# A change to a kernel

A Trainium2 kernel in Tile. Each change is traced through the code before it is run; then its result is given, and at the end why.

## The inputs

From the reference program:

~~~python
kernel_name = 'mk_metaformer_d4_conv_nchw128_50a030'
~~~

The reference program's inputs, by name, type and shape:

~~~text
x: float32 [4, 128, 64, 64]
L0_conv_w_reduce: float32 [32, 128]
L0_conv_b_reduce: float32 [32]
L0_conv_w_span: float32 [392, 32]
L0_conv_b_span: float32 [392]
L0_ffn_W: float32 [128, 128]
L0_ffn_V: float32 [128, 128]
L0_ffn_gamma: float32 [128]
L0_ffn_beta: float32 [128]
L1_conv_w_off: float32 [18, 128, 3, 3]
L1_conv_b_off: float32 [18]
L1_conv_w_mod: float32 [9, 128, 3, 3]
L1_conv_b_mod: float32 [9]
L1_conv_weight: float32 [128, 128, 3, 3]
L1_conv_bias: float32 [128]
L1_ffn_gate_w: float32 [64, 128]
L1_ffn_gate_b: float32 [64]
L1_ffn_weight1: float32 [64, 129, 512]
L1_ffn_weight2: float32 [64, 513, 128]
L2_conv_reweight: float32 [124, 128, 3, 3]
L2_conv_conv_w: float32 [4, 128, 3, 3]
L2_ffn_gate_w: float32 [64, 128]
L2_ffn_gate_b: float32 [64]
L2_ffn_weight1: float32 [64, 129, 512]
L2_ffn_weight2: float32 [64, 513, 128]
L3_conv_w_qkv: float32 [384, 128]
L3_conv_w_out: float32 [128, 128]
L3_conv_b_out: float32 [128]
L3_ffn_router_w: float32 [128, 8]
L3_ffn_router_b: float32 [8]
L3_ffn_expert_w: float32 [8, 128, 128]
L3_ffn_expert_b: float32 [8, 128]
~~~

## The kernel

This version passes the check below. Parts that the changes do not touch are left out, as marked.

~~~python
from contextlib import ExitStack
from functools import partial
import concourse.bass as bass
import concourse.tile as tile
from concourse import mybir
from concourse.masks import make_identity
from concourse._compat import with_exitstack
F32 = mybir.dt.float32
BF16 = mybir.dt.bfloat16
I32 = mybir.dt.int32
U32 = mybir.dt.uint32
AF = mybir.ActivationFunctionType
# ... lines 13 to 17 left out
P = 128
B, H, W = 4, 64, 64
N = H * W
CH = 512
NCH = N // CH
ROWS = CH // W
NT = N // P
class Net:
# ... lines 26 to 41 left out
    def row_of_ones(self, n, j):
        return self.ident[0:n, j : j + 1].to_broadcast([n, P])
    def chunk(self, b, c):
        return self.xs[:, b, c * CH : (c + 1) * CH]
    def layernorm(self, batches, eps, dst, sb, ps, banks=2, deep=1):
        self.centred(batches, eps, dst, sb, ps, banks, deep)()
    def centred(self, batches, eps, dst, sb, ps, banks=2, deep=1):
# ... lines 49 to 53 left out
        for j, (b, c) in enumerate(todo):
# ... lines 55 to 58 left out
            sq = sb.tile([P, CH], F32, name="ln_sq", tag="ln_sq", bufs=4)
            nc.scalar.activation(sq, pd, AF.Square)
            squares.append(sq)
# ... lines 62 to 74 left out
        def scaled():
            for j, (b, c) in enumerate(todo):
                rows = slice(32 * (j % 4), 32 * (j % 4) + 32)
                own = 32 * (j % 4) + j // 4
                pb = ps.tile([P, CH], F32, name="ln_r", tag="pd", bufs=banks)
                nc.tensor.matmul(
                    pb,
                    self.ident[rows, own : own + 1].to_broadcast([32, P]),
# ... lines 83 to 87 left out
                nc.vector.tensor_mul(d, d, as_shape(pb, d))
        return scaled
    def normed(self, b, eps, dst, sb, bank):
# ... lines 91 to 102 left out
        for c in range(NCH):
# ... lines 104 to 107 left out
            sq = sb.tile([P, CH], F32, name="ln_sq", tag="ln_sq", bufs=6)
            nc.scalar.activation(as_shape(sq, d), d, AF.Square)
            squares.append(sq)
# ... lines 111 to 118 left out
        for c in range(NCH):
            rows = slice(32 * (c % 4), 32 * (c % 4) + 32)
            own = 32 * (c % 4) + c // 4
            pb = bank()
            nc.tensor.matmul(
                pb, self.ident[rows, own : own + 1].to_broadcast([32, P]), rstd[rows], start=True, stop=True
            )
            d = dst(c)
            nc.vector.tensor_mul(d, d, as_shape(pb, d))
            if c % 2:
                yield
    def normed_groups(self, n, eps, sb, bank, scaled, by_scalar):
        nc = self.nc
        PN = n * NCH
        ds, rstds = {}, {}
        def stat(p, j, pv, squares):
# ... lines 135 to 137 left out
            if by_scalar[p]:
                nc.scalar.copy(d, pd)
            else:
                nc.vector.tensor_copy(d, pd)
            sq = sb.tile([P, CH], F32, name="ln_sq", tag="ln_sq", bufs=6)
            nc.scalar.activation(sq, pd, AF.Square)
            squares.append(sq)
# ... lines 145 to 154 left out
        def scale(p, r):
            pbs = []
            for q in range(4):
                rows = slice(32 * q, 32 * q + 32)
                own = 32 * q + r
                pb = bank("pb")
                nc.tensor.matmul(
                    pb, self.ident[rows, own : own + 1].to_broadcast([32, P]), rstds[p][rows], start=True, stop=True
                )
                pbs.append(pb)
            for q, pb in enumerate(pbs):
                j = 4 * r + q
                scaled(n * p + j // NCH, j % NCH, ds.pop((p, j)), pb)
        for p in range(B // n):
# ... lines 169 to 179 left out
            rstds[p] = rstd
# ... lines 181 to 186 left out
def padded_pair(net, pool, pad, name, n=2):
    side = H + 2 * pad
    out = []
    for i in range(n):
# ... lines 191 to 193 left out
        out.append(t)
    return out
def involution(net):
    tc, nc, ins = net.tc, net.nc, net.ins
    K, DIL, PAD, CR = 7, 2, 6, 32
# ... lines 199 to 205 left out
    with ExitStack() as ctx:
        dram = ctx.enter_context(tc.tile_pool(name="inv_dram", bufs=1, space=bass.MemoryType.DRAM))
        image = dram.tile([B, P, SIDE * SIDE + EXTRA], F32, name="inv_image")
        reds = dram.tile([B, NCH // 4, P, CH], F32, name="inv_reds")
        held = ctx.enter_context(tc.tile_pool(name="inv_in", bufs=2))
# ... lines 211 to 216 left out
        def reading(band, seen, red):
# ... lines 218 to 220 left out
            for k in range(TAPS):
                rows = slice(k * CR, (k + 1) * CR)
# ... lines 223 to 233 left out
        with tc.tile_pool(name="inv_a", bufs=2) as sb, tc.tile_pool(name="inv_a_ps", bufs=2, space=PSUM) as ps:
# ... lines 235 to 249 left out
            for m in range(TAPS * 2):
                nc.sync.dma_start(
                    bias[m * 16 : (m + 1) * 16].rearrange("p u n -> p (u n)"),
                    ins["L0_conv_b_span"][m : m + 1, :].to_broadcast([16, UNITS * BLOCKS]),
                )
            def bank(tag="pd"):
                return ps.tile([P, CH], F32, name=f"inv_{tag}", tag=tag, bufs={"pd": 2, "pv": 1, "pb": 4, "pr": 1}[tag])
            def inside(b, c):
                row = rows[(b * NCH + c) % len(rows)]
                return row, row[:, :, PAD : PAD + W]
# ... lines 260 to 268 left out
            def scaled(b, c, d, pb):
# ... lines 270 to 273 left out
                row, to = inside(b, c)
                nc.vector.tensor_mul(to, as_shape(d, to), as_shape(pb, to))
                first = (PAD + c * ROWS) * SIDE
                nc.sync.dma_start(
                    image[b, :, first : first + ROWS * SIDE], row.rearrange("p r x -> p (r x)")
                )
            loaded.append(band_tiles())
            first_band = reading(0, *loaded[0])
            with tc.manual_schedule(engines=ORDERED):
# ... lines 283 to 285 left out
                loaded.append(load(1))
        sb = ctx.enter_context(tc.tile_pool(name="inv", bufs=2))
        ps = ctx.enter_context(tc.tile_pool(name="inv_ps", bufs=1, space=PSUM))
        wspan = wspan.rearrange("p (i f n m) -> p i f n m", i=K, f=2, n=BLOCKS)
        wtap = [sb.tile([P, K, BLOCKS, 2 * t, 16], F32, name=f"wtap{t}", bufs=1) for t in (4, 3)]
        for half, eng in enumerate((nc.vector, nc.gpsimd)):
            m = 2 * (TAPS - half)
            for blk in range(BLOCKS):
                eng.tensor_copy(
                    wtap[half][:, :, blk], wspan[:, :, half, blk, 0:m].unsqueeze(3).to_broadcast([P, K, m, 16])
# ... lines 296 to 301 left out
        def make(unit, seen, red, n):
# ... lines 303 to 306 left out
            for blk in pair:
                prods.append(sb.tile([P, 2, CH], F32, name="inv_prod", tag="inv_prod", bufs=10))
            for h in range(2):
                for blk, prod in zip(pair, prods):
                    pk = ps.tile([P, CH], F32, name="inv_pk", tag="pk", bufs=6)
                    rg = slice(CR * (2 * (blk % 2) + h), CR * (2 * (blk % 2) + h) + CR)
# ... lines 313 to 320 left out
                    by = bias[0:m, unit, blk : blk + 1]
                    if blk == 1 or (blk == 3 and h == 0):
                        nc.scalar.activation(prod[0:m, h], pk[0:m], AF.Identity, bias=by)
                        nc.gpsimd.tensor_mul(of, view, of)
                    else:
                        nc.vector.scalar_tensor_tensor(
                            out=of, in0=as_shape(pk[0:m], of), scalar=by, in1=view, op0=ALU.add, op1=ALU.mult
# ... lines 328 to 341 left out
        with tc.manual_schedule(engines=ORDERED):
            late = []
            for band in range(B * H // BAND):
# ... lines 345 to 355 left out
                if band + 2 < B * H // BAND:
                    loaded.append(load(band + 2))
            for work in late:
                add(*work)
def recurrence(net, beside):
# ... lines 361 to 365 left out
    with ExitStack() as ctx:
        sb = ctx.enter_context(tc.tile_pool(name="rnn", bufs=1))
# ... lines 368 to 392 left out
        def scaled(b, c, d, pb):
            to = xn[:, :, b, c * PART : (c + 1) * PART].rearrange("p t s -> p s t")
            nc.vector.tensor_mul(to, as_shape(d, to), as_shape(pb, to))
        with (
            tc.tile_pool(name="rnn_a", bufs=1) as sa,
            tc.tile_pool(name="rnn_a_ps", bufs=1, space=PSUM) as pa,
            tc.manual_schedule(engines=ORDERED),
        ):
            def bank(tag="pd"):
                return pa.tile([P, CH], F32, name=f"rnn_{tag}", tag=tag, bufs={"pd": 3, "pv": 1, "pb": 4}[tag])
            pt = bank("pb")
# ... lines 404 to 407 left out
            pt = bank("pb")
# ... lines 409 to 429 left out
        ps = ctx.enter_context(tc.tile_pool(name="rnn_ps", bufs=2, space=PSUM))
# ... lines 431 to 471 left out
class Sampling:
    HATS, PICKED = (3, 4), 7
    def __init__(self, net, one, dram):
# ... lines 475 to 477 left out
        self.kept = [dram.tile([NCH, P, CH], F32, name=f"dcn_kept{b}") for b in range(B)]
        self.all_idx = [dram.tile([NCH, P, 4 * KK], I32, name=f"dcn_all_idx{b}") for b in range(B)]
        self.all_w = [dram.tile([NCH, P, 16 * KK], F32, name=f"dcn_all_w{b}") for b in range(B)]
        self.tables = [dram.tile([SIDE * SIDE + 1, 2, P], F32, name=f"dcn_table{b}") for b in range(B)]
# ... lines 482 to 497 left out
        for axis in range(2):
            grid = one.tile([P, NT, KK], I32, name="dcn_grid", tag="dcn_grid")
            for half in range(2):
                p = slice(64 * half, 64 * half + 64)
# ... lines 502 to 508 left out
            self.grids.append(t)
# ... lines 510 to 516 left out
        for k in range(len(self.HATS)):
            j = k * self.PICKED
            nc.vector.tensor_copy(self.cols[:, k, :], picks[:, j : j + 1].to_broadcast([P, P]))
            for p in range(3):
                two = picks[:, j + 1 + 2 * p : j + 3 + 2 * p].unsqueeze(2).to_broadcast([P, 2, P // 2])
# ... lines 522 to 526 left out
        for half in range(2):
            p = slice(64 * half, 64 * half + 64)
# ... lines 529 to 546 left out
def recurrence_and_deformable(net):
    with ExitStack() as ctx:
        dram = ctx.enter_context(net.tc.tile_pool(name="dcn_dram", bufs=1, space=bass.MemoryType.DRAM))
        one = ctx.enter_context(net.tc.tile_pool(name="dcn_early", bufs=1))
        deformable(net, recurrence(net, lambda: Sampling(net, one, dram)))
def deformable(net, sampling):
# ... lines 553 to 560 left out
    BANKS = {"pt": 2, "out": 1, "pd": 1, "pv": 1, "by": 2}
# ... lines 562 to 564 left out
    with ExitStack() as ctx:
        one = ctx.enter_context(tc.tile_pool(name="dcn", bufs=1))
        sb = ctx.enter_context(tc.tile_pool(name="dcn_s", bufs=2))
        ps = ctx.enter_context(tc.tile_pool(name="dcn_ps", bufs=2, space=PSUM))
# ... lines 569 to 573 left out
        for i in range(2):
            t = one.tile([P, CH], BF16, name=f"dcn_rowt{i}", bufs=1)
            nc.gpsimd.memset(t, 0.0)
            rowts.append(t)
# ... lines 578 to 582 left out
        def plan(b):
            def bank(tag="pd" if b else "pt"):
                return ps.tile([P, CH], F32, name=f"dcn_{tag}", tag=tag, bufs=BANKS[tag])
            def inside(c):
                return xp[:, PAD + c * ROWS : PAD + (c + 1) * ROWS, PAD : PAD + W]
            half, rstds = range(NCH // 2), []
            def centred(c, squares):
# ... lines 590 to 595 left out
                sq = sb.tile([P, CH], F32, name="ln_sq", tag="ln_sq", bufs=4)
                nc.scalar.activation(as_shape(sq, d), d, AF.Square)
                squares.append(sq)
            def deviations(squares):
# ... lines 600 to 607 left out
                rstds.append(rstd)
                yield
            def inverted(h):
                for i in range(4):
                    part = rstds[h][:, i * P : (i + 1) * P]
# ... lines 613 to 615 left out
                for i in range(4):
                    nc.tensor.transpose(pt[:, i * P : (i + 1) * P], rstds[h][:, i * P : (i + 1) * P], net.ident)
# ... lines 618 to 623 left out
            def scaled(c):
                rows = slice(32 * (c % 4), 32 * (c % 4) + 32)
                pb = bank()
                nc.tensor.matmul(
                    pb,
                    net.ident[rows, rows.start : rows.start + 1].to_broadcast([32, P]),
                    rstds[c // 4][rows],
# ... lines 631 to 635 left out
                nc.vector.tensor_mul(d, d, as_shape(pb, d))
                yield
            xts = []
            def turned(c):
# ... lines 640 to 642 left out
                else:
                    nc.scalar.copy(xt[:, 0, :], xts[-1][:, ROWS, :])
                xts.append(xt)
                for r0 in range(0, ROWS, 4):
# ... lines 647 to 651 left out
                    nc.scalar.copy(xt[:, r0 + 1 : r0 + 5, :], pt)
# ... lines 653 to 730 left out
        def places(b, off):
            frac, row = [], new("row")
# ... lines 733 to 735 left out
            at = slice(H0, H0 + NH)
            for axis in range(2):
                pos, low, lowi, over = new("pos"), new("low"), new("lowi", I32), new("over")
                frac.append(new(f"frac{axis}"))
# ... lines 740 to 761 left out
                if axis == 0:
                    nc.vector.tensor_scalar(row, low, float(SIDE), float(SIDE + 1), op0=ALU.mult, op1=ALU.add)
                else:
                    nc.vector.tensor_add(row, row, low)
                yield
            idx = new("idx", I32)
            nc.vector.tensor_copy(idx, row)
# ... lines 769 to 776 left out
            nc.vector.tensor_tensor(
                rows_of, apart.to_broadcast(shape), sampling.steps[:, :, :, 1:].to_broadcast(shape), ALU.add
# ... lines 779 to 782 left out
            nc.vector.tensor_mul(rows_of, rows_of, mask[:, :, at].unsqueeze(3).to_broadcast(shape))
# ... lines 784 to 811 left out
        def taken(rows, idx, c, k, i):
# ... lines 813 to 821 left out
            by = near_w[:, c % 2, i : i + 2, k, :].unsqueeze(3).to_broadcast([P, 2, 4, P])
            nc.vector.tensor_mul(near, near, by)
# ... lines 824 to 839 left out
        def fold(b, tile, turned):
            pf = ps.tile([P, CH], F32, name="dcn_pf", tag="by", bufs=BANKS["by"])
# ... lines 842 to 846 left out
        def hats(b, c, po, pieces, turned):
            def picked(which):
                by = ps.tile([P, CH], F32, name="dcn_by", tag="by", bufs=BANKS["by"])
                nc.tensor.matmul(by, which, rowt, start=True, stop=True)
                return by
            def across(k):
                by = picked(sampling.cols[:, k, :])
                hx = hxs[k] = sb.tile([P, CH], F32, name="dcn_hx", tag="dcn_hx", bufs=NH)
                nc.scalar.activation(hx, by, AF.Abs, bias=sampling.steps[:, 0, 0, 0:1])
            def bent(k):
                nc.scalar.activation(hxs[k], hxs[k], AF.Relu, bias=sampling.ones, scale=-1.0)
            def weighted(k, p):
                by = bys.pop(0)
                sq = sqs[k, p] = sb.tile([P, CH], F32, name="dcn_square", tag="dcn_square", bufs=4)
                nc.vector.tensor_mul(sq, hxs[k], by)
            def sampled(k, p):
                sq = sqs.pop((k, p))
                for i in range(Q4):
                    tile = Q4 * c + i - 1 + p
                    if 0 <= tile < NT:
                        cols = slice(i * P, (i + 1) * P)
                        nc.tensor.matmul(
                            po[0][:, cols], folded[tile][:, k * P : (k + 1) * P], sq[:, cols], start=False, stop=False,
# ... lines 870 to 872 left out
            pr = ps.tile([P, CH], BF16, name="dcn_pr", tag="by", bufs=BANKS["by"])
# ... lines 874 to 879 left out
            nc.scalar.copy(rowt[0:n], pr[0:n])
# ... lines 881 to 887 left out
            bys.append(picked(sampling.lines[:, 0, 0, :]))
            yield
            for m, (k, p) in enumerate(todo):
                weighted(k, p)
                if m + 1 < len(todo):
                    k1, p1 = todo[m + 1]
                    bys.append(picked(sampling.lines[:, k1, p1, :]))
# ... lines 895 to 906 left out
        with tc.manual_schedule(engines=ORDERED):
# ... lines 908 to 916 left out
            def at(lag, do, *args):
                later.setdefault(n + lag, []).append(partial(do, *args))
            def turn_back(k, pt, po, b, c):
                st = sb.tile([P, CH], F32, name="dcn_st", tag="st")
                nc.scalar.copy(st, pt[0])
# ... lines 922 to 944 left out
            for b in range(B):
# ... lines 946 to 955 left out
                for c in range(NCH):
                    nc.vector.tensor_copy(near_w[:, c % 2], w[:, Q4 * c : Q4 * c + Q4])
                    po = {}
                    busy.append(hats(b, c, po, pieces, turned))
# ... lines 960 to 982 left out
def deformable_in_full(net, sampling):
    tc, nc = net.tc, net.nc
    KK, Q4 = 9, 4
    with (
        tc.tile_pool(name="dfull", bufs=2) as sb,
        tc.tile_pool(name="dfull_ps", bufs=2, space=PSUM) as ps,
    ):
        for b in range(B):
            table = sampling.squares(sampling.tables[b])
            with tc.For_i(0, NCH, 1) as c:
                idx = sb.tile([P, Q4, KK], I32, name="dfull_idx", tag="idx")
                w = sb.tile([P, Q4, KK, 4], F32, name="dfull_w", tag="w")
                x = sb.tile([P, CH], F32, name="dfull_x", tag="x")
                nc.sync.dma_start(
                    idx.rearrange("p t k -> p (t k)"),
                    sampling.all_idx[b][bass.ds(c, 1)].rearrange("o p j -> (o p) j"),
                )
                nc.sync.dma_start(
                    w.rearrange("p t k q -> p (t k q)"),
                    sampling.all_w[b][bass.ds(c, 1)].rearrange("o p j -> (o p) j"),
                )
                nc.sync.dma_start(x, sampling.kept[b][bass.ds(c, 1)].rearrange("o p t -> (o p) t"))
                po = ps.tile([P, CH], F32, name="dfull_out", tag="out")
                for k in range(KK):
                    pt = ps.tile([P, CH], F32, name="dfull_pt", tag="pt")
                    for i in range(Q4):
                        g = sb.tile([P, 4, P], F32, name="dfull_g", tag="g")
                        nc.gpsimd.indirect_dma_start(
                            out=g.rearrange("p q c -> p (q c)"),
                            out_offset=None,
                            in_=table,
                            in_offset=bass.IndirectOffsetOnAxis(ap=idx[:, i, k : k + 1], axis=0),
                        )
                        nc.vector.tensor_mul(g, g, w[:, i, k, :].unsqueeze(2).to_broadcast([P, 4, P]))
                        for q in range(4):
                            nc.tensor.matmul(
                                pt[:, i * P : (i + 1) * P],
                                g[:, q, :],
                                net.ident,
                                start=q == 0,
                                stop=q == 3,
                            )
                    st = sb.tile([P, CH], F32, name="dfull_st", tag="st")
                    nc.scalar.copy(st, pt)
                    nc.tensor.matmul(po, sampling.wk[:, k, :], st, start=k == 0, stop=k == KK - 1)
                nc.vector.scalar_tensor_tensor(
                    out=x, in0=po, scalar=sampling.bias, in1=x, op0=ALU.add, op1=ALU.add
                )
                nc.sync.dma_start(sampling.kept[b][bass.ds(c, 1)].rearrange("o p t -> (o p) t"), x)
            nc.sync.dma_start(as_chunks(net.xs[:, b, :]), sampling.kept[b].rearrange("c p t -> p c t"))
def expert_choice(net, layer):
    tc, nc, ins = net.tc, net.nc, net.ins
    E, D, HID = 64, P, 512
    NH = HID // P
    EG = 4
    GROUPS = E // EG
    CG = P // EG
    PAIRS = B // 2
    K, ROW = 8, P + 16
    EARLY, LATE = 4, 1
    GONE = -3.0e38
    w1, w2 = ins[f"L{layer}_ffn_weight1"], ins[f"L{layer}_ffn_weight2"]
# ... lines 1045 to 1050 stand in the diff
        nc.sync.dma_start(gate, ins[f"L{layer}_ffn_gate_w"])
        gbias = keep.tile([P, 1], F32, name="moe_gbias")
        b2 = keep.tile([P, D], F32, name="moe_b2")
        for i in range(2):
            nc.sync.dma_start(gbias[i * E : (i + 1) * E], ins[f"L{layer}_ffn_gate_b"])
            nc.sync.dma_start(b2[i * E : (i + 1) * E], w2[:, HID, :])
        b1 = keep.tile([E, HID], F32, name="moe_b1")
        nc.sync.dma_start(b1, w1[:, D, :])
        b1t = keep.tile([P, NH, E], F32, name="moe_b1t")
        pooled = keep.tile([P, E, B], F32, name="moe_pooled")
        FROM = E - EG
        back = keep.tile([P, PAIRS, FROM + P], F32, name="moe_back")
        nc.gpsimd.memset(back, 0.0)
        for b in range(B):
            at = FROM + E * (b % 2)
            nc.gpsimd.tensor_copy(back[:, b // 2, at : at + EG], net.ident[:, b:P:CG])
        chosen = [keep.tile([P, N], F32, name=f"moe_chosen{i}") for i in range(PAIRS)]
        totals = [keep.tile([P, 1], F32, name=f"moe_total{i}") for i in range(PAIRS)]
        cgate = keep.tile([D, E], F32, name="moe_cgate")
        behind = keep.tile([P, 1], F32, name="moe_behind")
        nc.gpsimd.memset(behind[0:E], 0.0)
        nc.gpsimd.memset(behind[E:P], float(N))
        tops = {}
        negs = [keep.tile([P, 1], F32, name=f"moe_neg{p}") for p in range(PAIRS)]
        def mark(p):
            lg = chosen[p]
            nc.vector.match_replace(out=lg, in_to_replace=tops[p], in_values=lg, imm_value=GONE)
        def choose(p, exps):
            lg = chosen[p]
            nc.vector.scalar_tensor_tensor(
                out=lg, in0=lg, scalar=GONE, in1=exps, op0=ALU.is_equal, op1=ALU.mult
            )
        def load(g):
            wp = early if g % (EARLY + LATE) < EARLY else late
            e0 = g * EG
            t1 = wp.tile([D, EG, HID], F32, name="moe_w1", tag="w1")
            nc.sync.dma_start(t1, w1[e0 : e0 + EG, 0:D, :].rearrange("e d h -> d e h"))
            t2 = wp.tile([P, EG, NH * D], F32, name="moe_w2", tag="w2")
            nc.sync.dma_start(t2, w2[e0 : e0 + EG, 0:HID, :].rearrange("e (p i) o -> p e (i o)", i=NH))
            return t1, t2
        weights = [load(g) for g in range(EARLY)]
        with (
            tc.tile_pool(name="moe_a", bufs=2) as sb,
            tc.tile_pool(name="moe_a_ps", bufs=3, space=PSUM) as ps,
            tc.manual_schedule(engines=ORDERED),
        ):
            def bank(tag, name):
                return ps.tile([P, CH], F32, name=f"moe_{name}", tag=tag, bufs={"a": 3, "b": 3}.get(tag, 1))
            stats = {}
            def stat(p, j):
                if j == 0:
                    stats[p] = (bank("pv", "pv"), [])
# ... lines 1103 to 1109 stand in the diff
                    variances(p, j // 4 - 1)
            def variances(p, r):
                pv, squares = stats[p]
                for q in range(4):
                    nc.tensor.matmul(
                        pv[32 * q : 32 * q + 32],
                        net.ewin[:, 31 - r : 63 - r],
                        squares[4 * r + q],
                        start=r == 0,
                        stop=r == 3,
                    )
            rstds, turned = {}, {}
            def scales(p):
                variances(p, 3)
                rstd = sb.tile([P, CH], F32, name="moe_rstd", tag="moe_rstd")
                nc.scalar.activation(rstd, stats[p][0], AF.Sqrt, bias=net.eps[1e-5])
                rstds[p] = rstd
            def inverted(p):
                nc.vector.reciprocal(rstds[p], rstds[p])
            def turn_scales(p):
                pt = bank("a", "pr")
                for k in range(4):
                    nc.tensor.transpose(pt[:, k * P : (k + 1) * P], rstds[p][:, k * P : (k + 1) * P], net.ident)
                turned[p] = sb.tile([P, 2, NCH, 4], F32, name="moe_turned", tag="moe_turned")
                nc.vector.tensor_copy(
# ... lines 1135 to 1154 stand in the diff
            for q in range(4):
                group = slice(32 * q, 32 * q + 32)
                for r in range(2):
                    for i in range(2):
                        at = 32 * q + 2 * i + r
                        nc.gpsimd.tensor_copy(
                            own[group, r, i * E : (i + 1) * E], net.ident[group, at : at + 1].to_broadcast([32, E])
                        )
            def rows(b, c):
                p, i = divmod(b, 2)
                pt = bank("b", "pt")
                for t in range(4):
                    tok = slice((4 * c + t) * P, (4 * c + t + 1) * P)
                    nc.tensor.transpose(pt[:, t * P : (t + 1) * P], net.xs[:, b, tok], net.ident)
                xt = xts[(b * NCH + c) % len(xts)]
                nc.scalar.copy(xt[:, :, 0:P], pt.rearrange("p (t d) -> p t d", d=P))
                nc.scalar.copy(xt[:, :, P], turned[p][:, i, c, :])
                first = i * N + c * CH
                nc.sync.dma_start(tables[p][first : first + CH, :].rearrange("(t p) r -> p t r", p=P), xt)
            places, shares, asked = {}, {}, {}
            def largest(p):
                top = keep.tile([P, K], F32, name=f"moe_top{p}")
                nc.vector.max(out=top, in_=chosen[p])
                tops[p] = top
                place = sb.tile([P, K], U32, name="moe_place", tag="moe_place")
                nc.vector.max_index(out=place, in_max=top, in_values=chosen[p])
                row = sb.tile([P, K], F32, name="moe_row", tag="moe_row")
                nc.vector.tensor_copy(row, place)
                nc.vector.tensor_scalar(row, row, behind, None, op0=ALU.add)
                places[p] = sb.tile([P, K], I32, name="moe_idx", tag="moe_idx")
                nc.vector.tensor_copy(places[p], row)
# ... lines 1186 to 1192 stand in the diff
                shares[p] = sb.tile([P, K], F32, name="moe_share", tag="moe_share")
                nc.scalar.activation(shares[p], tops[p], AF.Exp, bias=negs[p])
                nc.vector.tensor_reduce(totals[p], sums[p], AX.X, ALU.add)
            def ask(p, j):
                if j == 0:
                    asked[p] = sb.tile([P, K, ROW], F32, name="moe_asked", tag="moe_asked")
                nc.gpsimd.indirect_dma_start(
                    out=asked[p][:, j, :],
                    out_offset=None,
                    in_=tables[p],
                    in_offset=bass.IndirectOffsetOnAxis(ap=places[p][:, j : j + 1], axis=0),
                )
            def pool(p):
                nc.vector.reciprocal(totals[p], totals[p])
                nc.vector.tensor_scalar_mul(shares[p], shares[p], totals[p])
                acc = bank("acc", "acc")[:, 0 : 2 * E]
                for j in range(K):
                    diag = sb.tile([P, P], F32, name="moe_diag", tag="moe_diag", bufs=4)
                    nc.vector.tensor_scalar(
                        diag,
                        net.ident,
                        shares[p][:, j : j + 1],
                        asked[p][:, j, P : P + 1],
                        op0=ALU.mult,
                        op1=ALU.mult,
                    )
                    nc.tensor.matmul(acc, asked[p][:, j, 0:P], diag, start=j == 0, stop=j == K - 1)
                raw = sb.tile([P, 2 * E], F32, name="moe_raw", tag="moe_raw")
                nc.scalar.copy(raw, acc)
                pc = bank("a", "pc")[:, 0 : 2 * E]
                nc.tensor.matmul(pc, net.cent, raw, start=True, stop=True)
                nc.vector.tensor_copy(
                    pooled[:, :, 2 * p : 2 * p + 2], pc.rearrange("p (i e) -> p e i", e=E)
                )
            for j in range(2 * NCH):
                stat(0, j)
            scales(0)
            inverted(0)
            for j in range(5):
                stat(1, j)
            turn_scales(0)
            pg = bank("b", "pg")
            nc.tensor.matmul(pg[:, 0:E], net.cent, gate, start=True, stop=True)
            nc.vector.tensor_copy(cgate, pg[:, 0:E])
            for c in range(NCH):
                logits(0, c)
# ... lines 1239 to 1258 stand in the diff
                rows(3, c)
                ask(0, c)
            for c in range(NCH):
                exponentials(1, c)
            denominators(1)
            for j in range(K):
                ask(1, j)
            pool(0)
            pg = bank("b", "pb").rearrange("p (i c) -> p i c", i=NH)
            for i in range(NH):
                nc.tensor.transpose(pg[:, i, 0:E], b1[:, i:HID:NH], net.ident[0:E, 0:E])
            nc.vector.tensor_copy(b1t, pg[:, :, 0:E])
            pool(1)
        ob = ctx.enter_context(tc.tile_pool(name="moe_out", bufs=1))
        ots = [ob.tile([P, D], F32, name=f"moe_ot{i}") for i in range(PAIRS)]
        with (
            tc.tile_pool(name="moe_b", bufs=2) as sb,
            tc.tile_pool(name="moe_b_ps", bufs=2, space=PSUM) as ps,
            tc.tile_pool(name="moe_w_b", bufs=LATE) as late,
            tc.manual_schedule(engines=ORDERED),
        ):
            def first(g):
                e0 = g * EG
                t1, t2 = weights.pop(0) if weights else load(g)
                ph = phs[g % 2]
                for j in range(EG):
                    nc.tensor.matmul(
                        ph[j * CG : j * CG + B], pooled[:, e0 + j, :], t1[:, j, :], start=True, stop=True
                    )
                hs = sb.tile([P, HID], F32, name="moe_hs", tag="hs")
                nc.scalar.copy(hs, ph)
                return hs, t2
            def turn(g, hs):
                e0 = g * EG
                pt = ps.tile([P, NH, EG, CG], F32, name="moe_pt2", tag="pt2")
                for i in range(NH):
                    nc.tensor.transpose(pt[:, i].rearrange("p j k -> p (j k)"), hs[:, i:HID:NH], net.ident)
                act = sb.tile([P, NH, EG, B], F32, name="moe_act", tag="act", bufs=3)
                nc.vector.tensor_add(
                    act,
                    pt[:, :, :, 0:B],
                    b1t[:, :, e0 : e0 + EG].unsqueeze(3).to_broadcast([P, NH, EG, B]),
                )
                nc.scalar.activation(act, act, AF.Gelu)
                return act
            def second(g, act, t2):
                po = pos[g % 2]
                for i in range(NH):
                    for j in range(EG):
                        nc.tensor.matmul(
# ... lines 1309 to 1352 left out
        with tc.tile_pool(name="moe_c_ps", bufs=8, space=PSUM) as ps:
            for p in range(PAIRS):
                for c in range(NCH):
                    for i in range(2):
                        py = ps.tile([P, CH], F32, name="moe_py", tag="py")
                        part = slice(i * E, (i + 1) * E)
# ... lines 1359 to 1363 left out
def convolution(net):
# ... lines 1365 to 1370 left out
    with (
        tc.tile_pool(name="conv_dram", bufs=1, space=bass.MemoryType.DRAM) as dram,
        tc.tile_pool(name="conv", bufs=2) as sb,
        tc.tile_pool(name="conv_ps", bufs=2, space=PSUM) as ps,
    ):
        spread = [dram.tile([NCH, CH], F32, name=f"conv_spread{b}") for b in range(B)]
# ... lines 1377 to 1382 left out
        for t in terms:
            for row in (0, SIDE - 1):
                nc.gpsimd.memset(t[:, :, row, :], 0.0)
# ... lines 1386 to 1398 left out
        def bank(tag="pd"):
            return ps.tile([P, CH], F32, name=f"conv_{tag}", tag=tag, bufs={"pd": 4, "po": 3, "pv": 1}[tag])
        def clipped(b):
# ... lines 1402 to 1415 left out
            for c in range(NCH):
# ... lines 1417 to 1420 left out
                sq = sb.tile([P, CH], F32, name="ln_sq", tag="ln_sq", bufs=6)
                nc.scalar.activation(sq, pd, AF.Square)
                squares.append(sq)
# ... lines 1424 to 1436 left out
            if b:
                for r in range(2):
                    nc.sync.dma_start(spread[b][4 * r : 4 * r + 4, :], rstd[r:P:32])
                ways = []
                def way(c):
                    by = sb.tile([P, CH], F32, name="conv_by", tag="conv_by", bufs=4)
                    nc.sync.dma_start(by, spread[b][c : c + 1, :].to_broadcast([P, CH]))
                    ways.append(by)
                for c in range(4):
                    way(c)
                for _ in range(5):
                    yield
            for r in range(2):
                pbs = ways[4 * r : 4 * r + 4] if b else []
                for q in range(0 if b else 4):
                    rows = slice(32 * q, 32 * q + 32)
                    own = 32 * q + r
                    pb = bank()
                    nc.tensor.matmul(
                        pb,
                        net.ident[rows, own : own + 1].to_broadcast([32, P]),
# ... lines 1458 to 1461 left out
                    pbs.append(pb)
                for q, pb in enumerate(pbs):
                    d = inside(4 * r + q)
                    nc.vector.tensor_mul(d, d, as_shape(pb, d))
                    if b and r == 0:
                        way(4 + q)
                    nc.vector.tensor_scalar(d, d, -1.0, 1.0, op0=ALU.max, op1=ALU.min)
                    if q % 2:
                        yield
                        first = PAD + (4 * r + q - 1) * ROWS
                        rows = slice(first, first + 2 * ROWS)
# ... lines 1473 to 1503 left out
def attention(net):
# ... lines 1505 to 1510 left out
    with ExitStack() as ctx:
        dram = ctx.enter_context(tc.tile_pool(name="att_dram", bufs=1, space=bass.MemoryType.DRAM))
        waiting = [dram.tile([P, N], F32, name=f"att_waiting{b}") for b in range(B)]
        keys = [dram.tile([P, N], F32, name=f"att_keys{b}") for b in range(B)]
        kept = dram.tile([B, P, N], F32, name="att_kept")
        spread = dram.tile([B, NCH, CH], F32, name="att_spread")
        one = ctx.enter_context(tc.tile_pool(name="att", bufs=1))
# ... lines 1518 to 1531 left out
        with tc.tile_pool(name="att_w_ps", bufs=1, space=PSUM) as ps:
# ... lines 1533 to 1537 left out
        with tc.tile_pool(name="att_s", bufs=2) as sb, tc.tile_pool(name="att_ps", bufs=1, space=PSUM) as ps:
            ks = sb.tile([P, N], F32, name="att_k", bufs=1)
            vals = sb.tile([P, NT, P], F32, name="att_vals", bufs=1)
            def bank(dtype=F32):
                return ps.tile([P, CH], dtype, name="att_m", tag="m", bufs=1)
# ... lines 1543 to 1547 left out
            def by_halves(out, w, x):
                for h in range(2):
                    part = slice(h * CH // 2, (h + 1) * CH // 2)
                    for q in range(4):
                        r = slice(32 * q, 32 * q + 32)
# ... lines 1553 to 1565 left out
            def project(b, bank):
# ... lines 1567 to 1571 left out
                for c in range(NCH):
                    pd = bank()
                    yield from by_halves(pd, net.cent, net.chunk(b, c))
                    sq = sb.tile([P, CH], F32, name="att_sq", tag="att_sq", bufs=4)
                    nc.scalar.activation(sq, pd, AF.Square)
                    squares.append(sq)
                    yield
                    if c % 4 == 3:
                        pv = bank()
                        r = c // 4
                        for h in range(2):
                            part = slice(h * CH // 2, (h + 1) * CH // 2)
# ... lines 1584 to 1616 left out
                nc.sync.dma_start(spread[b].rearrange("c (k p) -> (c k) p", p=P), lines)
                ways = []
                def way(c):
                    by = sb.tile([P, CH], F32, name="att_by", tag="att_by")
                    nc.sync.dma_start(by, spread[b, c : c + 1].to_broadcast([P, CH]))
                    ways.append(by)
                way(0)
                way(1)
                yield
                for c in range(NCH):
                    cols = slice(c * CH, (c + 1) * CH)
                    pk = bank()
                    yield from by_halves(pk, cw[:, P : 2 * P], net.chunk(b, c))
                    if b == 0:
                        nc.vector.tensor_mul(ks[:, cols], ways[c], pk)
                    else:
                        k = sb.tile([P, CH], F32, name="att_kq", tag="att_kq")
                        nc.vector.tensor_mul(k, ways[c], pk)
# ... lines 1635 to 1640 left out
                    nc.vector.scalar_tensor_tensor(
                        out=q, in0=pq, scalar=SCALE, in1=ways[c], op0=ALU.mult, op1=ALU.mult
                    )
                    if c + 2 < NCH:
                        way(c + 2)
# ... lines 1646 to 1655 left out
            def values(b, c, half):
# ... lines 1657 to 1669 left out
                if half == 1:
                    nc.vector.tensor_mul(
                        vals[:, QT * c : QT * (c + 1), :],
                        pv,
                        state[b][1][:, c, :].unsqueeze(2).to_broadcast([P, QT, P]),
                    )
            lows, shifts = {}, {}
            def begin(g, two):
# ... lines 1678 to 1680 left out
                for j in range(2):
                    h = 2 * two + j
                    r = slice(h * DH, (h + 1) * DH)
# ... lines 1684 to 1696 left out
            def spread_shift(g):
                pb = bank()
                nc.tensor.matmul(pb[:, 0:2], net.row_of_ones(32, 0), high, start=True, stop=True)
                shifts[g] = sb.tile([P, 2], F32, name="att_shift", tag="att_shift")
                nc.vector.tensor_copy(shifts[g], pb[:, 0:2])
            def scores(g, t, ex):
# ... lines 1703 to 1705 left out
                for h in range(HEADS):
                    r = slice(h * DH, (h + 1) * DH)
# ... lines 1708 to 1717 left out
            def product(block, t, ex):
                if t == 0:
                    block["pv"] = ps.tile([P, CH], F32, name="att_pv", tag="pv", bufs=1)
                for h in range(HEADS):
                    r = slice(h * DH, (h + 1) * DH)
# ... lines 1723 to 1745 left out
            def total(block, half):
                if half == 0:
                    block["po"] = bank()
                part = slice(half * CH // 2, (half + 1) * CH // 2)
# ... lines 1750 to 1768 left out
            def project_out(block, g, half):
# ... lines 1770 to 1772 left out
                part = slice(half * CH // 2, (half + 1) * CH // 2)
                for h in range(HEADS):
                    r = slice(h * DH, (h + 1) * DH)
# ... lines 1776 to 1781 left out
            with tc.manual_schedule(engines=ORDERED):
# ... lines 1783 to 1797 left out
                def at(slot, do, *args):
                    queue.setdefault(slot, []).append(partial(do, *args))
# ... lines 1800 to 1868 left out
def attention_in_full(net, kept, flag, cw, wo, bo, ones_f):
# ... lines 1870 to 1873 left out
    with (
        tc.tile_pool(name="full", bufs=1) as one,
        tc.tile_pool(name="full_s", bufs=2) as sb,
        tc.tile_pool(name="full_ps", bufs=1, space=PSUM) as ps,
    ):
# ... lines 1879 to 1885 left out
        def bank(dtype=F32):
            return ps.tile([P, CH], dtype, name="full_b", tag="b", bufs=4)
        def head(h):
            return slice(h * DH, (h + 1) * DH)
        def prepared(c):
            cols = slice(c * CH, (c + 1) * CH)
            pd = bank()
            nc.tensor.matmul(pd, net.cent, xb[:, cols], start=True, stop=True)
            sq = sb.tile([P, CH], F32, name="full_sq", tag="sq")
            nc.scalar.activation(sq, pd, AF.Square)
            pv = bank()
            nc.tensor.matmul(pv, net.ewin[:, 31:32].to_broadcast([P, P]), sq, start=True, stop=True)
            by = sb.tile([P, CH], F32, name="full_by", tag="by")
            nc.scalar.activation(by, pv, AF.Sqrt, bias=net.eps[1e-6])
            nc.vector.reciprocal(by, by)
            d = sb.tile([P, CH], F32, name="full_d", tag="d")
            nc.vector.tensor_mul(d, by, pd)
            return d
        def projected(c, d):
            cols = slice(c * CH, (c + 1) * CH)
# ... lines 1906 to 1912 left out
            for t in range(QT):
                tok = slice(t * P, (t + 1) * P)
                nc.tensor.matmul(pv[:, tok], d[:, tok], cw[:, 2 * P : 3 * P], start=True, stop=True)
            nc.vector.tensor_copy(vals[:, QT * c : QT * (c + 1), :], pv.rearrange("p (t c) -> p t c", c=P))
        def lowest(c):
            low = sb.tile([P, QT, HEADS], F32, name="full_low", tag="low")
            for t in range(QT):
                tok = slice(c * CH + t * P, c * CH + (t + 1) * P)
# ... lines 1921 to 1940 left out
        def attended(c, rows):
            cols = slice(c * CH, (c + 1) * CH)
# ... lines 1943 to 1979 left out
def top2_experts(net):
    tc, nc, ins = net.tc, net.nc, net.ins
    E, Q4 = 8, 4
    QUADS = B * NCH // Q4
    with ExitStack() as ctx:
        one = ctx.enter_context(tc.tile_pool(name="top2", bufs=1))
        sb = ctx.enter_context(tc.tile_pool(name="top2_s", bufs=2))
        ps = ctx.enter_context(tc.tile_pool(name="top2_ps", bufs=2, space=PSUM))
# ... lines 1988 to 1990 left out
        nc.sync.dma_start(br[:, 0, :], ins["L3_ffn_router_b"].to_broadcast([P, E]))
        be = one.tile([P, Q4, P], F32, name="top2_be")
# ... lines 1993 to 2002 left out
        for i in range(2):
            t = one.tile([P, Q4, P], F32, name=f"top2_gates{i}")
            nc.vector.memset(t, 0.0)
            gates.append(t)
            t = one.tile([P, Q4, P], BF16, name=f"top2_pieces{i}")
            nc.gpsimd.memset(t, 0.0)
            pieces.append(t)
# ... lines 2010 to 2018 left out
        own = one.tile([P, E], BF16, name="top2_own")
        nc.gpsimd.tensor_copy(own, ours)
        def bank(tag):
            return ps.tile([P, CH], F32, name=f"top2_{tag}", tag=tag, bufs={"pw": 4}.get(tag, 2))
# ... lines 2023 to 2025 left out
        def of_token(t):
            return t.unsqueeze(2).to_broadcast([P, 16, E])
        def first_best(lg, name):
            most = small(f"most{name}")
            nc.vector.tensor_reduce(most, lg, AX.X, ALU.max)
            hit = small(f"hit{name}", E)
            nc.vector.tensor_tensor(hit, lg, of_token(most), ALU.is_equal)
# ... lines 2033 to 2038 left out
        def centred_weights():
            pc = bank("pd")
            nc.tensor.matmul(pc[:, 0:32], net.cent, wr, start=True, stop=True)
            nc.scalar.copy(cwr, pc[:, 0:32])
            for i in range(2):
                pc = bank("pw")
                half = slice(4 * i, 4 * i + 4)
                nc.tensor.matmul(pc, net.cent, we[:, half, :].rearrange("p e c -> p (e c)"), start=True, stop=True)
                nc.vector.tensor_copy(cwe[:, half, :].rearrange("p e c -> p (e c)"), pc)
        def choose(pt, halves, g, split):
# ... lines 2049 to 2059 left out
            lg = small("lg", E)
            lg4 = lg.rearrange("p (k q) e -> p k q e", q=Q4)
            nc.vector.tensor_mul(lg4, v[:, :, :, 0:E], rstd.unsqueeze(3).to_broadcast([P, Q4, Q4, E]))
            nc.vector.tensor_add(lg, lg, br.to_broadcast([P, 16, E]))
            yield
            most0, hit0 = yield from first_best(lg, 0)
            yield
            rest = small("rest", E)
            nc.vector.scalar_tensor_tensor(
                out=rest, in0=hit0, scalar=-3e38, in1=lg, op0=ALU.mult, op1=ALU.add
# ... lines 2070 to 2086 left out
            for i in range(2):
                nc.vector.tensor_copy(dst[:, 1, i], src[:, i])
                left = sb.tile([P, Q4, Q4, 4], F32, name="top2_left", tag="top2_left")
                nc.vector.tensor_mul(left, src[:, i], rstd.unsqueeze(3).to_broadcast([P, Q4, Q4, 4]))
# ... lines 2091 to 2097 left out
        def prepare(quad):
# ... lines 2099 to 2108 left out
            pl = bank("pd")
            for q in range(Q4):
                nc.tensor.matmul(
                    pl[32 * q : 32 * q + 32], cwr, net.chunk(b, r * Q4 + q), start=True, stop=True
                )
            lt = sb.tile([P, CH], F32, name="top2_lt", tag="top2_lt")
            nc.scalar.copy(lt, pl)
            yield
            pt = bank("pd")
            for k in range(Q4):
                tok = slice(k * P, (k + 1) * P)
# ... lines 2120 to 2127 left out
            nc.scalar.copy(gt, pg)
            yield
            pb = ps.tile([P, CH], BF16, name="top2_pb", tag="pd", bufs=2)
            for k in range(Q4):
                nc.tensor.transpose(pb[:, k * P : (k + 1) * P], split[:, k, :], ident_b)
            gb = sb.tile([P, CH], BF16, name="top2_gb", tag="top2_gb")
            nc.scalar.copy(gb, pb)
            made[quad] = (gt, gb)
            yield
        def gated(quad, q, i):
# ... lines 2138 to 2140 left out
            for j in range(4):
                rows = slice(32 * j, 32 * j + 32)
                pw = bank("pw")
                nc.tensor.matmul(
                    pw,
                    own[rows, 2 * q + i : 2 * q + i + 1].to_broadcast([32, P]),
# ... lines 2147 to 2150 left out
                out.append(pw)
# ... lines 2152 to 2252 left out
~~~

## The check

Each version is built for the chip and then run in the instruction-level simulator with its race detector on. The run must end, and the outputs must be finite and agree with the reference within bounds. A version can fail by a data race, a semaphore race, a deadlock, NaN or inf, wrong values, a read of memory that it has not written, or a refusal by the build. The simulator fills memory that was never written with NaN and refuses most reads of bytes that still belong to an earlier tile. Tile gives a tile its slot at its first write; tiles of one tag take their slots in the order in which the code first writes them, while other ready work may be reordered; a deadlock over slots is found when the kernel is built. The race detector takes semaphore waits and drains, with what follows from them, as order. Queue order serves between TensorE's matmuls and transposes, except in the row-tile case below; on another engine it does not order a compute instruction's write after an earlier compute instruction's read, whatever the distance. It also counts as data races, when nothing orders them, two engines on one PSUM bank and 32-partition quadrant, reads included; two matmuls from different row tiles of one tiling mode into one bank and quadrant; and two Pool instructions in which different Q7 cores both read or both write the same 16 partitions, the cores being counted from each operand's start partition. A wait on an engine's compute instruction covers its earlier compute instructions. Most reads of SBUF or PSUM bytes last written under another tensor's name are refused, padding included.

## Change 1, to the kernel above

~~~diff
--- before.py
+++ after.py
@@ -1045,6 +1045,7 @@
     with ExitStack() as ctx:
         dram = ctx.enter_context(tc.tile_pool(name="moe_dram", bufs=1, space=bass.MemoryType.DRAM))
         tables = [dram.tile([2 * N, ROW], F32, name=f"moe_table{p}") for p in range(PAIRS)]
+        spread = dram.tile([2 * NCH, CH], F32, name="moe_spread")
         keep = ctx.enter_context(tc.tile_pool(name="moe", bufs=1))
         early = ctx.enter_context(tc.tile_pool(name="moe_w", bufs=EARLY))
         gate = keep.tile([D, E], F32, name="moe_gate")
@@ -1103,7 +1104,7 @@
                 pv, squares = stats[p]
                 pd = bank("a", "pd")
                 nc.tensor.matmul(pd, net.cent, net.chunk(2 * p + j // NCH, j % NCH), start=True, stop=True)
-                sq = sb.tile([P, CH], F32, name="moe_sq", tag="moe_sq", bufs=5)
+                sq = sb.tile([P, CH], F32, name="moe_sq", tag="moe_sq", bufs=4)
                 nc.scalar.activation(sq, pd, AF.Square)
                 squares.append(sq)
                 if j % 4 == 1 and j > 4:
@@ -1135,20 +1136,39 @@
                     turned[p].rearrange("p i (a q) k -> p k q (i a)", q=4),
                     pt.rearrange("p (k q r) -> p k q r", q=4, r=32)[:, :, :, 0:4],
                 )
+            ways = []
+            def spread_scales():
+                for r in range(4):
+                    nc.sync.dma_start(spread[4 * r : 4 * r + 4, :], rstds[1][r:P:32])
+                for c in range(2):
+                    way(c)
+            def way(c):
+                by = sb.tile([P, CH], F32, name="moe_by", tag="moe_by")
+                for i in range(2):
+                    row = i * NCH + c
+                    nc.sync.dma_start(by[i * E : (i + 1) * E], spread[row : row + 1, :].to_broadcast([E, CH]))
+                ways.append(by)
             def logits(p, c):
-                pb, pl = bank("b", "rb"), bank("a", "pl")
-                q = c % 4
-                rows = slice(32 * q, 32 * q + 32)
-                nc.tensor.matmul(pb, own[rows, c // 4, :], rstds[p][rows], start=True, stop=True)
+                pl = bank("a", "pl")
+                if p == 0:
+                    pb = bank("b", "rb")
+                    q = c % 4
+                    rows = slice(32 * q, 32 * q + 32)
+                    nc.tensor.matmul(pb, own[rows, c // 4, :], rstds[p][rows], start=True, stop=True)
                 for i in range(2):
                     nc.tensor.matmul(
                         pl[i * E : (i + 1) * E], cgate, net.chunk(2 * p + i, c), start=True, stop=True
                     )
                 lg = chosen[p][:, c * CH : (c + 1) * CH]
-                nc.scalar.copy(lg, pb)
-                nc.vector.tensor_mul(lg, lg, pl)
+                if p == 0:
+                    nc.scalar.copy(lg, pb)
+                    nc.vector.tensor_mul(lg, lg, pl)
+                else:
+                    nc.vector.tensor_mul(lg, ways[c], pl)
+                    if c + 2 < NCH:
+                        way(c + 2)
                 nc.scalar.activation(lg, lg, AF.Identity, bias=gbias)
-            xts = [sb.tile([P, 4, ROW], F32, name=f"moe_xt{i}", bufs=1) for i in range(5)]
+            xts = [sb.tile([P, 4, ROW], F32, name=f"moe_xt{i}", bufs=1) for i in range(4)]
             for t in xts:
                 nc.gpsimd.memset(t[:, :, P:ROW], 0.0)
             own = sb.tile([P, 2, 2 * E], F32, name="moe_own", bufs=1)
@@ -1186,7 +1206,7 @@
                 nc.vector.tensor_scalar_mul(negs[p], top[:, 0:1], -1.0)
             sums = [sb.tile([P, NCH], F32, name=f"moe_sums{p}", bufs=1) for p in range(PAIRS)]
             def exponentials(p, c):
-                sq = sb.tile([P, CH], F32, name="moe_sq", tag="moe_sq", bufs=5)
+                sq = sb.tile([P, CH], F32, name="moe_sq", tag="moe_sq", bufs=4)
                 lg = chosen[p][:, c * CH : (c + 1) * CH]
                 nc.scalar.activation(sq, lg, AF.Exp, bias=negs[p], accum_out=sums[p][:, c : c + 1])
             def denominators(p):
@@ -1239,20 +1259,18 @@
             largest(0)
             for j in range(5, 2 * NCH):
                 stat(1, j)
-                if j % 3 == 0:
-                    rows(0, j // 3 - 2)
             scales(1)
             inverted(1)
-            for c in range(4, NCH):
+            spread_scales()
+            for c in range(NCH):
                 rows(0, c)
-                exponentials(0, c - 4)
+            for c in range(NCH):
+                rows(1, c)
+                exponentials(0, c)
             turn_scales(1)
             for c in range(NCH):
                 logits(1, c)
-                if c < 4:
-                    exponentials(0, c + 4)
-                for n in (2 * c, 2 * c + 1):
-                    rows(1 + n // NCH, n % NCH)
+                rows(2, c)
             denominators(0)
             largest(1)
             for c in range(NCH):
~~~

### Trace

1. Hunks in order.
- Hunk 1: a DRAM tile `spread` `[2 * NCH, CH]` = [16, 512] in `moe_dram`.
- Hunk 2: `moe_sq` in `stat` goes from `bufs=5` to `bufs=4`.
- Hunk 3: new `ways`, `spread_scales` and `way` (tag `moe_by`, pool `moe_a`, 2 slots). `logits` for p = 1 takes its scale from `ways[c]` instead of a PSUM bank "b". `xts` shrinks from 5 tiles to 4.
- Hunk 4: `moe_sq` in `exponentials` also gets 4 slots.
- Hunk 5: the calls of `rows`, `exponentials`, `spread_scales` and `logits(1, c)` are put in a new order.

2. Row map of the spread. `variances(p, r)` puts `squares[4 * r + q]` into row 32q + r, through `ewin[:, 31 - r : 63 - r]` and `pv[32 * q : 32 * q + 32]`. The copy `spread[4 * r : 4 * r + 4, :], rstds[1][r:P:32]` takes rows r, 32+r, 64+r, 96+r, so spread row 4r+q is chunk j = 4r+q.
- r = 0 fills rows 0..3, r = 1 rows 4..7, r = 3 rows 12..15; all 16 rows are written.
- `row = i * NCH + c`: c = 0 reads rows 0 and 8, c = 7 reads rows 7 and 15.
- The old path used `at = 32 * q + 2 * i + r` with q = c % 4 and r = c // 4, that is j = 8i + c. Both paths pick the same row, so the values agree.

3. Who writes before who reads? `inverted(1)` precedes `spread_scales()`, so the spread stores take the reciprocals. `spread` is a pool tile, so Tile tracks its writes and the loads in `way`. The Trainium skill's DMA page warns that queue order does not order a DMA reading what an earlier DMA wrote; Tile's semaphore on that read-after-write supplies the wait. `by` is written in partitions 0..63 and 64..127, all 128, before `tensor_mul`.

4. Slots of `moe_by`. way(0) and way(1) fill both slots. `logits(1, 0)` reads `ways[0]`, then `way(2)` takes that slot; `logits(1, 5)` issues `way(7)`, and c = 6, 7 issue none. Each reuse follows its reader in the code. Operands: `nc.vector.tensor_mul(lg, ways[c], pl)` has one PSUM input, `pl`, and an SBUF output, which the vector engine allows. No fault here.

5. Space in `moe_a`, per partition: `moe_by` adds 2 x 2048 = 4096 bytes; `moe_sq` gives back 2048; one `xts` tile gives back 4 x 144 x 4 = 2304. The sum is -256 bytes, so the pool does not grow.

6. Does `moe_sq` at 4 slots suffice for p = 0? Squares are consumed by `if j % 4 == 1 and j > 4`, so `variances(0, 0)` comes at j = 5, after the centring matmul of j = 5.
- j = 0..3 fill four slots. The Square of j = 4 waits for the slot of square 0, which `variances(0, 0)` frees.
- TensorE goes on: pd(4), then pd(5), whose bank "a" (3 banks) comes from pd(2), already read by its Square. Then `variances(0, 0)` reads squares 0..3, all written, and frees them.
- Middle trip j = 8: its Square waits for `variances(0, 1)` at j = 9; pd(9) takes the bank of pd(6), whose Square is done. `scales(0)` ends with `variances(0, 3)` and frees all four.
This stretch moves on.

7. Does the same hold for p = 1? There the code breaks after five: `for j in range(5): stat(1, j)`, then `turn_scales(0)`, the `cgate` matmul, all eight `logits(0, c)` and `largest(0)`, and only then `for j in range(5, 2 * NCH): stat(1, j)`.
- Squares (1,0)..(1,3) take all four slots. No `variances(1, ...)` has been called, since j = 4 does not meet `j % 4 == 1`.
- Square (1,4) needs a fifth slot. Before the change, `bufs=5` supplied it. Now it needs the release of square (1,0), which only `variances(1, 0)` at j = 5 gives.
- ScalarE in code order therefore stands at the Square of (1,4). Every `nc.scalar.copy(lg, pb)` of `logits(0, c)` is behind it.

8. Can TensorE reach `variances(1, 0)` meanwhile? Its order: the transposes of `turn_scales(0)`, `pg`, `logits(0, 0..7)`, pd(1,5), `variances(1, 0)`.
- Banks "a": pd(1,4) stays held, its reader being the stuck Square. The other two go round: `pr` is freed by the vector copy, then pl for c = 0 and c = 1 take both.
- pl(0) is freed by `nc.vector.tensor_mul(lg, lg, pl)`, which needs `lg` from `nc.scalar.copy(lg, pb)`, behind the stuck Square. pl(1) likewise.
- Banks "b": `pg` is freed by the vector copy into `cgate`; rb for c = 0, 1, 2 fill the three, each freed by the same ScalarE copies.
- At c = 2, pb is written, then pl finds no bank "a". TensorE stops there.
The circle: Square (1,4) waits for `variances(1, 0)`; that stands behind pl(2); pl(2) waits for the `tensor_mul` of c = 0 or the Square; that `tensor_mul` waits for a ScalarE copy behind the Square.

9. Could ScalarE run the copies first? The block is under `tc.manual_schedule(engines=ORDERED)`. The definition of `ORDERED` is among the left-out lines 13 to 17. If it names TensorE and ScalarE, as its use round code ordered by hand suggests, nothing can pass the Square. If ScalarE were free, ready copies could go ahead and the circle would open.

10. Remaining places. `rows(0, c)` and `rows(1, c)` follow `turn_scales(0)`; `rows(2, c)` follows `turn_scales(1)`; `rows(3, c)` precedes `ask(1, j)`. All of table 0 is written before `ask(0, c)`. The `xts` ring uses `len(xts)`, so four tiles rotate, tails memset in all. `exponentials(0, c)` still covers c = 0..7 before `denominators(0)`. These close.

11. Weighing: mapping, spread ordering, operands and space hold. The fault is the fifth square of p = 1 with four slots, its release standing behind matmuls that need ScalarE. It holds on every schedule that keeps the code's order on both engines, and should be found as the kernel is built. The forecast is a deadlock, with the unseen `ORDERED` as the one reserve.

Verdict before the run: it deadlocks (chance of passing: 6 in 100).

### Result

The version deadlocked.

~~~text
DeadlockException: Deadlock detected!
Tile moe_sq_24945 (needed by I-24946, InstActivation from kernel.py::1108) is waiting for a slot of tag 'moe_sq' (without tag= or offset=, a tile's tag is its name) of pool 'moe_a' (bufs=4); all of that tag's slots are held by moe_sq_24929, moe_sq_24933, moe_sq_24937, moe_sq_24941.
Tile moe_w1_25749 (needed by I-25750, InstDMACopy from kernel.py::1088) is waiting for a slot of tag 'w1' of pool 'moe_w' (bufs=4); all of that tag's slots are held by moe_w1_24791, moe_w1_24795, moe_w1_24799, moe_w1_24803.
Tile moe_w2_25751 (needed by I-25752, InstDMACopy from kernel.py::1090) is waiting for a slot of tag 'w2' of pool 'moe_w' (bufs=4); all of that tag's slots are held by moe_w2_24793, moe_w2_24797, moe_w2_24801, moe_w2_24805.
Tile moe_pl_24973 (needed by I-24976, InstMatmult from kernel.py::1159) is waiting for a slot of tag 'a' of pool 'moe_a_ps' (bufs=3); all of that tag's slots are held by moe_pd_24943, moe_pl_24957, moe_pl_24965.
If the tiles on a line above must be live at the same time, raise bufs= for their tag or give some of them another tag.
  line 2267, in kernel: with tile.TileContext(nc) as tc:
~~~

## Trying a fix

Step 7 found it: `moe_sq_24945` is the fifth square of p = 1, and the four holders are squares (1,0) to (1,3). `moe_pl_24973` is step 8's stop. Stopping the first `stat(1, j)` loop after four fits `bufs=4` and takes no space.

~~~diff
--- before.py
+++ after.py
@@ -1249,5 +1249,5 @@
             scales(0)
             inverted(0)
-            for j in range(5):
+            for j in range(4):
                 stat(1, j)
             turn_scales(0)
@@ -1258,5 +1258,5 @@
                 logits(0, c)
             largest(0)
-            for j in range(5, 2 * NCH):
+            for j in range(4, 2 * NCH):
                 stat(1, j)
             scales(1)
~~~

Squares (1,0) to (1,3) fill the four slots, and the copies of `logits(0, c)` no longer stand behind a fifth. Square (1,4) now comes after `largest(0)`, and TensorE needs only pd(1,5) to reach `variances(1, 0)`, as for p = 0. All sixteen chunks are still counted once, and no pool grows. The remaining risk is a fault in the new spread loads or the reordered `rows` that the build's stop hid; their traced order looks sound. Chance of passing: 86 in 100.

The patched version passed the check.

The run confirms that stopping the first loop at four cures the deadlock with four slots, and that the spread loads and the moved `rows` calls pass in the simulator; the patched version was not run on a chip. The patch gives up one `stat` queued ahead of `turn_scales(0)`, its matmul and Square, and nothing of the change. Raising `bufs` back to 5 in both `moe_sq` lines was another place; whether that fits in SBUF is untested.

## Why change 1 failed

The rule is the message's: a tile waits until a slot of its tag is free. Where the engines keep the code's order, as under `tc.manual_schedule`, a split loop may therefore not write more tiles before the split than the tag has slots where the release that the next tile needs stands, directly or through other engines, behind later work of the engine that waits to write it.

Before the change the fifth slot protected the split after `range(5)`: the fifth Square could run at once, and the scalar copies of `logits(0, c)` were not behind a wait. The `w1` and `w2` lines are likely only loads for a later phase, held back by the same stop.

On a chip. The build stops while the instructions are being ordered, so no program exists and nothing reaches a chip.

The trace in hindsight. The deciding steps 7 and 8 hold: the passing run bears out the count of slots against squares. Tag `b` is not listed as waiting, as step 8 has it.

Step 9 rested on the left-out `ORDERED`. The deadlock agrees with its assumption that nothing passes the Square, though the message does not print that list; its remark that the circle would open with a free scalar engine is not run. The patched version keeps the spread through DRAM and the four slots, so its pass in the simulator supports steps 2 to 4, 6 and 10; for step 5 it shows that the build's allocation fits, not the sum itself. One phrase of step 6 is wrong: `scales(0)` does not end with `variances(0, 3)` but calls it first and the `Sqrt` follows; the release of the four squares is the same.

To carry over. When a change lowers `bufs` of a tag, count the tiles written before the first instruction that releases one, at every place where the loop is split, and check whether that release stands behind work that needs an instruction queued after the waiting write on the same engine.
